# A change to a kernel

A Trainium2 kernel in raw Bass. Each change is traced through the code before it is run; then its result is given, and at the end why.

## The inputs

The reference program's inputs, by name, type and shape:

~~~text
x: float32 [1250, 512]
src: int32 [41250]
dst: int32 [41250]
L0_gnn_W1: float32 [512, 1024]
L0_gnn_att_src1: float32 [8, 128]
L0_gnn_att_dst1: float32 [8, 128]
L0_gnn_b1: float32 [1024]
L0_gnn_W2: float32 [1024, 512]
L0_gnn_att_src2: float32 [8, 64]
L0_gnn_att_dst2: float32 [8, 64]
L0_gnn_b2: float32 [512]
L1_gnn_Wq: float32 [2, 512, 512]
L1_gnn_bq: float32 [2, 512]
L1_gnn_Wk: float32 [2, 512, 512]
L1_gnn_Wv: float32 [2, 512, 512]
L1_gnn_Wo: float32 [2, 512, 512]
L1_gnn_bo: float32 [2, 512]
L1_gnn_W1: float32 [2, 256, 512]
L1_gnn_b1: float32 [2, 256]
L1_gnn_W2: float32 [2, 512, 256]
L1_gnn_b2: float32 [2, 512]
L1_gnn_g1: float32 [2, 512]
L1_gnn_beta1: float32 [2, 512]
L1_gnn_g2: float32 [2, 512]
L1_gnn_beta2: float32 [2, 512]
L1_gnn_ln_g: float32 [512]
L1_gnn_ln_b: float32 [512]
~~~

## The kernel

This version passes the check below. Parts that the changes do not touch are left out, as marked.

~~~python
import itertools
import math
from contextlib import ExitStack, contextmanager
import concourse.bass as bass
from concourse import mybir
ALU = mybir.AluOpType
ACT = mybir.ActivationFunctionType
AX_X = mybir.AxisListType.X
F32 = mybir.dt.float32
F32R = mybir.dt.float32r
F16 = mybir.dt.float16
BF16 = mybir.dt.bfloat16
# ... lines 13 to 50 left out
def wait_item(eng, sem, step, ago=0):
# ... lines 52 to 60 left out
class Kernel:
# ... lines 62 to 70 left out
    def sb(self, name, shape, dt=F32):
        return self.ctx.enter_context(self.nc.sbuf_tensor(name, shape, dt))
    def sem(self, name):
        self.stage_sems.append(self.nc.alloc_semaphore(name))
        return self.stage_sems[-1]
# ... lines 76 to 87 left out
def stage_front(k, ends, x_cols, w, w_turned, atts, x_sb, gat, a_src_rows, log_rows):
    nc, P, T, N, E, H = k.nc, k.P, k.T, k.N, k.E, k.H
    G, R, W, RING, SUMS = k.groups, k.reach, k.span, 40, 3
# ... lines 91 to 96 left out
    CH = M // H
    DST = 32
# ... lines 99 to 115 left out
    with k.stage("stage_front") as ctx:
        def sb(what, shape, dt=F32):
            return ctx.enter_context(nc.sbuf_tensor(f"{what}_fr", shape, dt))
# ... lines 119 to 161 left out
        block = ctx.enter_context(nc.Block("front"))
# ... lines 163 to 225 left out
        def _(pool):
            pool.memset(k.ident[:], 0.0).then_inc(zeroed, 1)
            pool.memset(att_blocks[:], 0.0).then_inc(att_zeroed, 1)
            pool.iota(group_base[:], [[k.P, k.groups]], base=0, channel_multiplier=0,
                      allow_small_or_imprecise_dtypes=True).then_inc(based, 1)
            pool.iota(k.node_row[:], [[1, N]], base=0, channel_multiplier=0,
                      allow_small_or_imprecise_dtypes=True).then_inc(based, 1)
            pool.wait_ge(zeroed, 1)
            pool.affine_select(out=k.ident[:], in_=k.ident[:], compare_op=ALU.not_equal, fill=1.0,
                               base=0, pattern=[[-1, 128]], channel_multiplier=1).then_inc(ident_made, 1)
            pool.memset(k.ones[:], 1.0).then_inc(ident_made, 1)
            pool.memset(k.ones_row[:], 1.0).then_inc(ident_made, 1)
        @block.vector
        def _(dve):
# ... lines 240 to 270 left out
            def hots(g):
# ... lines 272 to 276 left out
                for a, b in ring_runs(lo, hi):
                    made = dve.tensor_tensor(offset_hot[:, a % RING:a % RING + b - a].rearrange("p r (j w) -> p r j w", w=2),
# ... lines 279 to 438 left out
        def _(pe):
# ... lines 440 to 448 left out
            def weigh_atts():
                pe.wait_ge(w_turned_loaded, 16)
                pe.wait_ge(att_placed, 1)
                for head in range(H):
                    made = pe.matmul(wa_rows_bank, att_blocks[:, head * (DST + H):(head + 1) * (DST + H)], w_turned_sb[:, head],
# ... lines 454 to 513 left out
def stage_count_all(k):
    nc, P, T, N = k.nc, k.P, k.T, k.N
    name = "count_all"
    R = divisor(k.chunks, 8)
    groups = k.chunks // R
    batches = [(R * b // 3, R * (b + 1) // 3) for b in range(3)]
    with k.stage("stage_count_all") as ctx:
# ... lines 521 to 528 left out
        block = ctx.enter_context(nc.Block(name))
# ... lines 530 to 532 left out
        def _(dve):
            dve.sem_inc(hot_free, R)
            with dve.Fori(0, T) as t:
                with dve.Fori(0, groups) as g:
                    for r in range(R):
                        c = k.pad_left + g * R + r
                        dve.wait_ge(hot_free, (t * groups + g) * R + r + 1)
                        dve.tensor_scalar(src_hot[:, r], k.node_row[0:P, :], k.end_cols[:, 0, bass.ds(c, 1)], None,
                                          ALU.is_equal).then_inc(src_ready, 1)
        @block.tensor
        def _(pe):
            def group(t, slot, g, first, last):
                for r in range(R):
                    pe.wait_ge(src_ready, (t * groups + g) * R + r + 1)
                    pe.wait_ge(dst_ready, (t * groups + g) * R + r + 1)
                    for a, n in pieces(N):
                        product = pe.matmul(sums(slot, a, n), dst_hot[:, r], src_hot[:, r, a:a + n],
                                            start=first and r == 0, stop=last and r == R - 1)
                    product.then_inc(hot_free, 1)
            def tile(t, slot):
                pe.wait_ge(sums_free, t + 1)
                group(t, slot, 0, True, False)
                with pe.Fori(1, groups - 1) as g:
                    group(t, slot, g, False, False)
                group(t, slot, groups - 1, False, True)
            with pe.Fori(0, T // 2) as i:
                tile(i * 2, 0)
                tile(i * 2 + 1, 1)
        @block.scalar
        def _(act):
            act.sem_inc(sums_free, 2)
            def group(t, g):
                done = (t * groups + g) * R
                for b in range(len(batches) + 1):
                    if b < len(batches):
                        lo, hi = batches[b]
                        for r in range(lo, hi):
                            act.activation(distance[:, r], k.node_row[0:P, bass.ds(t * P, P)], ACT.Abs,
                                           bias=k.minus_targets[:, bass.ds(k.pad_left + g * R + r, 1)]).then_inc(distance_done, 1)
# ... lines 572 to 596 left out
def stage_logs(k, log_rows):
    nc, P, T, N = k.nc, k.P, k.T, k.N
    with k.stage("stage_logs") as ctx:
        logs = ctx.enter_context(nc.sbuf_tensor("logs", [P, 2, N], F32))
# ... lines 601 to 613 left out
        block = ctx.enter_context(nc.Block("logs"))
# ... lines 615 to 617 left out
        def _(sp):
            sp.wait_ge(rows_done, T)
            for t in range(T):
                own = slice(t * P, (t + 1) * P)
                sp.dma_start(log_rows[own, own], plain_diag[:, t]).then_inc(diag_stored, 16)
            sp.wait_ge(diag_stored, 16 * T)
        @block.gpsimd
        def _(pool):
            pool.memset(least[:], LEAST_COUNT).then_inc(least_set, 1)
            pool.sem_inc(tile_done, 2)
            with pool.Fori(0, T // 2) as i:
                for slot in range(2):
                    t = i * 2 + slot
                    pool.wait_ge(tile_done, t + 1)
                    pool.tensor_tensor(loop_counts[:, slot], diag(t), k.ident[0:P, 0:P], ALU.add).then_inc(loops_added, 1)
        @block.scalar
        def _(act):
            act.preload_act_table_set(EXP_LN)
            act.wait_ge(least_set, 1)
            def step(s):
                wait_item(act, rows_done, s, ago=2)
                act.activation(logs[:, s.slot], k.log_counts[:, s.item, :], ACT.Ln, bias=least[:])
                act.wait_ge(tile_done, s.item + 1)
                wait_item(act, loops_added, s)
                act.activation(loop_logs[:, s.slot], loop_counts[:, s.slot], ACT.Ln, bias=least[:]).then_inc(logs_ready, 1)
            run_steps(act, T, 0, step)
        @block.vector
        def _(dve):
            def step(s):
                last = s.back(2)
                if last.live():
                    wait_item(dve, rows_done, last)
                    dve.tensor_tensor(diag(last.item), loop_logs[:, last.slot], loop_fence[:, last.slot], ALU.min
                                      ).then_inc(tile_done, 1)
                if s.live():
                    dve.tensor_scalar(fence[:, s.slot], k.log_counts[:, s.item, :], -0.5, -2 * NO_EDGE, ALU.add, ALU.mult)
                m = s.back(1)
                if m.live():
                    wait_item(dve, fences_ready, m)
                    wait_item(dve, logs_ready, m)
                    block_at = bass.ds(m.item * P, P)
                    dve.tensor_tensor(plain_diag[:, m.item, :], logs[:, m.slot, block_at], fence[:, m.slot, block_at], ALU.min)
                    dve.tensor_tensor(k.log_counts[:, m.item, :], logs[:, m.slot], fence[:, m.slot], ALU.min
                                      ).then_inc(rows_done, 1)
                if s.live():
                    wait_item(dve, loops_added, s)
                    dve.tensor_scalar(loop_fence[:, s.slot], loop_counts[:, s.slot], -0.5, -2 * NO_EDGE, ALU.add, ALU.mult
                                      ).then_inc(fences_ready, 1)
            run_steps(dve, T, 2, step)
class GatBuffers:
    def __init__(self, k, ctx, hidden):
# ... lines 669 to 678 left out
        ctx.enter_context(nc.sbuf_tensor("gat_room", [128, sum(sizes) // 4], F32))
# ... lines 680 to 683 left out
        self.rows = self.at("rows1", [P, T, hidden], F32, self.ROWS)
# ... lines 685 to 692 left out
def stage_gat(k, gat, w2, bias1, atts, bias2, x, a_src_rows, log_rows, turned_w, next_w, next_source):
# ... lines 694 to 703 left out
    A = gat.EARLY
# ... lines 705 to 711 left out
    CH = (gat.hidden // H, w2.shape[1] // H)
    with k.stage("stage_gat") as ctx:
        def sb(what, shape, dt=F32):
            return ctx.enter_context(nc.sbuf_tensor(f"{what}_gat", shape, dt))
# ... lines 716 to 744 left out
        max_done, early_exp_done, logs_done, shift_done, added, stats_done, moments_done, spread_done, deviation_done, \
            next_loaded, next_high_done, next_low_done = (
# ... lines 747 to 767 left out
        block = ctx.enter_context(nc.Block("gat"))
# ... lines 769 to 851 left out
        def _(pe):
# ... lines 853 to 860 left out
            def weigh(u):
# ... lines 862 to 865 left out
                for i in range(T):
                    rows = gat.h1[0:P, head // 4, i, head % 4 * CH[0]:(head % 4 + 1) * CH[0]]
# ... lines 868 to 947 left out
        def _(act):
# ... lines 949 to 1004 left out
            def bend(t):
# ... lines 1006 to 1012 left out
                for c in range(K):
                    made = act.activation(y_slots[t % 2][:, c], x_bank(t, c), ACT.Relu, bias=bias_cols[:, c:c + 1])
# ... lines 1015 to 1021 left out
            def save_src(t):
                act.wait_ge(a_turned, t + 1)
                act.copy(a_src_t[:, own_cols(t)], a_bank(t))
                act.activation(a_low_t[:, own_cols(t)], a_bank(t), ACT.Copy, scale=NEG_SLOPE).then_inc(a_saved, 1)
            def save_spread(j):
# ... lines 1027 to 1029 left out
                act.activation(gat.pair[0:P, 0, 1, a:b], spread_bank(j), ACT.Copy, scale=NEG_SLOPE).then_inc(spread_saved, 1)
# ... lines 1031 to 1077 left out
        def _(pool):
            for c in range(NEXT):
                pool.wait_ge(next_high_done, c + 1)
                pool.tensor_tensor(next_w[2][:, c], next_w[0][:, c], next_w[1][:, c].bitcast(F32), ALU.subtract).then_inc(next_low_done, 1)
        @block.vector
        def _(dve):
            def ramp(u):
# ... lines 1085 to 1097 left out
                dve.scalar_tensor_tensor(probs[:, u % PROBS], gat.pair[0:P, head % 2, 0], (gat.gap1, gap2)[layer][:, t, head:head + 1],
                                         gat.pair[0:P, head % 2, 1], ALU.add, ALU.max).then_inc(ramp_done, 1)
            def mask(u):
                t = place(u)[2]
                dve.wait_ge(ramp_done, u + 1)
                dve.tensor_tensor_reduce(probs[:, u % PROBS], probs[:, u % PROBS], k.log_counts[:, t],
                                         -1.0, -FLOOR, ALU.add, ALU.min, neg_max[:, column(u)]).then_inc(masked, 1)
            def safe(u):
                dve.wait_ge(exp_done, u + 1)
                dve.tensor_scalar(sums_safe[:, column(u)], sums[:, column(u)], TINY, None, ALU.add).then_inc(sum_safe, 1)
# ... lines 1108 to 1110 left out
            def safe_pair(u):
                both = slice(u % COLUMNS, u % COLUMNS + 2)
                dve.wait_ge(exp_done, u + 2)
                dve.tensor_scalar(sums_safe[:, both], sums[:, both], TINY, None, ALU.add).then_inc(sum_safe, 2)
# ... lines 1115 to 1150 left out
            def lower_w(c):
                dve.wait_ge(w_high_done, c + 1)
                dve.tensor_tensor(w_low[:, c], w_rows[:, c], w_high[:, c].bitcast(F32), ALU.subtract).then_inc(w_low_done, 1)
# ... lines 1154 to 1157 left out
            def shift_early():
# ... lines 1159 to 1161 left out
                dve.tensor_tensor(early_shift[:], early_max[:], early_logs[:], ALU.subtract).then_inc(shift_done, 1)
# ... lines 1163 to 1169 left out
            def spread_early():
# ... lines 1171 to 1174 left out
                dve.tensor_scalar(early_spread[:], gat.moments[:, :, 1], EPS, None, ALU.add).then_inc(spread_done, 1)
# ... lines 1176 to 1182 left out
            def weigh_atts(t):
# ... lines 1184 to 1188 left out
                for i, (weighed, done) in enumerate(((src_weighed, src_done), (dst_weighed, dst_done))):
                    if t >= 1:
                        dve.wait_ge(done, t)
                    dve.tensor_tensor(h_att[:, i], h2[:, t], att_rows[:, i], ALU.mult).then_inc(weighed, 1)
                    dve.wait_ge(weighed, t + 1)
                    dve.tensor_reduce(a_all[:, t, i], h_att[:, i].rearrange("p (h c) -> p h c", h=H), AX_X, ALU.add
                                      ).then_inc(done, 1)
# ... lines 1196 to 1204 left out
            dve.tensor_scalar(gap2[:], a_all[:, :, 1], 1.0 - NEG_SLOPE, None, ALU.mult).then_inc(gap_done, 1)
            attend(1)
class LayerBuffers:
    def __init__(self, k, ctx, gat, base, hidden):
        nc, P, T, N, D, H = k.nc, k.P, k.T, k.N, k.D, k.H
        C, W, CH = D // 128, 2 * P, D // H
        F = hidden // 128
# ... lines 1212 to 1214 left out
        self.k_halves = base
# ... lines 1216 to 1219 left out
        self.y, self.v_rows = gat.ROWS, gat.ROWS + gat.HALF
        self.q_first = gat.ROWS + 2 * gat.HALF
        self.wq = self.q_first + 8 * H * W
# ... lines 1223 to 1231 left out
        ctx.enter_context(nc.sbuf_tensor("layer_room", [128, (self.e + 8 * D - base) // 4], F32))
    def at(self, name, shape, dt, place):
        return self.nc.alloc_sbuf_tensor_at(name, shape, dt, offset=place)
    def halves(self, name, ins, outs, place):
        high = self.at(f"{name}_high", [128, ins, outs], F32R, place)
        low = self.at(f"{name}_low", [128, ins, outs], F32R, place + 4 * ins * outs)
        rows = self.at(f"{name}_rows", [128, ins, outs], F32, place + 4 * ins * outs)
        return rows, high, low
def three_passes(pe, out, x_high, x_low, w_high, w_low, first, last):
    pe.matmul(out, w_high, x_high, start=first, stop=False)
# ... lines 1242 to 1248 stand in the diff
    SCALE = float(CH) ** -0.5
    closing = k.layer == 0
    A = gat.EARLY
    LATE = range(A, T)
    with k.stage(f"stage_qkv{k.layer}") as ctx:
        def sb(what, shape, dt=F32):
            return ctx.enter_context(nc.sbuf_tensor(f"{what}_qkv{k.layer}", shape, dt))
# ... lines 1256 to 1261 left out
        bias, scaled_bias = sb("bias", [128, C]), sb("scaled_bias", [128, C])
        bias_loaded, bias_scaled, high_done, low_done, q_summed, k_summed, v_summed, q_saved, q_high_done, \
            q_low_done, k_high_done, k_low_done, v_saved = (
                k.sem(f"{what}_qkv{k.layer}") for what in ("bias_loaded", "bias_scaled", "high_done", "low_done", "q_summed",
                                                  "k_summed", "v_summed", "q_saved", "q_high_done", "q_low_done",
# ... lines 1267 to 1272 stand in the diff
        if closing:
            e = at("e", [P, 2, D], F32, places.e)
            neg_max, sums, shift, logs_of = (sb(what, [P, T]) for what in ("neg_max", "sums", "shift", "logs_of"))
            stats, moments = sb("stats", [P, T - A, 6]), sb("moments", [P, T - A, 2])
            spread, deviation, inverse = (sb(what, [P, T - A]) for what in ("spread", "deviation", "inverse"))
            max_done, exp_done, logs_done, shift_done, added, stats_done, moments_done, spread_done, deviation_done, \
# ... lines 1279 to 1282 left out
        block = ctx.enter_context(nc.Block(f"qkv{k.layer}"))
# ... lines 1284 to 1297 left out
        def nodes(s):
            return slice(s * W, (s + 1) * W)
        def k_at(rows, odd, s):
            return k_halves[own(rows)].rearrange("p (c odd) n -> p odd c n", odd=2)[:, odd][:, :, nodes(s)]
        @block.sync
        def _(sp):
            for j in range(loaded, 3):
                for c in range(C):
                    sp.dma_start(weights[j][0][:, c], sources[j][c * 128:(c + 1) * 128, :]).then_inc(w_loaded[j][c], 16)
                if j == loaded:
                    sp.dma_start(bias[:], bq.rearrange("(c p) -> p c", p=128), allow_slow_non_contiguous=True
                                 ).then_inc(bias_loaded, 16)
            if loaded == 3:
                sp.dma_start(bias[:], bq.rearrange("(c p) -> p c", p=128), allow_slow_non_contiguous=True
                             ).then_inc(bias_loaded, 16)
            def store_rows(t):
                sp.wait_ge(normed, t + 1)
                for a, b in row_parts(P):
                    sp.dma_start(x_rows[t * P + a:t * P + b, :], gat.y[a:b, t, :]).then_inc(rows_stored, 16)
# ... lines 1317 to 1321 left out
            def store_q(r):
                sp.wait_ge(q_low_done, r + 1)
                for odd in range(2):
                    for half in range(2):
                        sp.dma_start(q_rows.rearrange("r c (pair odd) half n -> r odd half c pair n", odd=2)[r, odd, half],
                                     q_out[own(odd), half].bitcast(F32)).then_inc(k.q_stored, 16)
            def load_logs(t):
                for a, b in row_parts(P):
                    sp.dma_start(logs[a:b, t], log_rows[t * P + a:t * P + b, :]).then_inc(prefetched, 16)
            if closing:
                for t in range(A):
                    store_rows(t)
            store_k(0)
            store_q(0)
            if closing:
# ... lines 1337 to 1342 stand in the diff
            store_q(1)
            sp.wait_ge(k.q_stored, 64)
            for copy in range(2):
                sp.dma_start(q_first[own(copy)].bitcast(F32), q_rows[0]).then_inc(prefetched, 16)
            store_k(2)
            store_q(2)
            if closing:
# ... lines 1350 to 1365 left out
        def _(pe):
# ... lines 1367 to 1376 left out
            def by_columns(i, s):
                _, high, low = weights[i]
# ... lines 1379 to 1383 left out
                for o in range(C):
                    for c in range(C):
                        if s == i == o == 0:
                            pe.wait_ge(low_done, c + 1)
                        total = three_passes(pe, product(i, o), x_high[:, s % 2, c], x_low[:, s % 2, c],
                                             high[:, c, o * 128:(o + 1) * 128], low[:, c, o * 128:(o + 1) * 128],
                                             c == 0, c == C - 1)
                total.then_inc((k_summed, q_summed)[i], 1)
            def by_rows(s):
                _, high, low = weights[2]
# ... lines 1394 to 1396 left out
                for t in range(2):
                    for c in range(C):
                        xh, xl = (v[:, s % 2, c, t * P:(t + 1) * P] for v in (x_high, x_low))
                        for i, (v, w) in enumerate(((xh, high), (xh, low), (xl, high))):
                            total = pe.matmul(v_bank(t), v, w[:, c, :], start=c == 0 and i == 0, stop=c == C - 1 and i == 2)
                total.then_inc(v_summed, 1)
            if closing:
                turn(0)
                turn(1)
            for s in range(CHUNKS):
                by_columns(0, s)
                if closing and s == 0:
# ... lines 1409 to 1411 left out
                if closing and s == 1:
                    turn(4)
                    turn(5)
                if closing and s == 2:
# ... lines 1416 to 1418 left out
                if closing and s == 1:
                    turn(6)
                    turn(7)
        @block.scalar
        def _(act):
            def cut_x(s):
                if s >= 2:
# ... lines 1426 to 1431 stand in the diff
                    act.copy(x_high[:, s % 2], x[:, :, nodes(s)]).then_inc(high_done, C)
            def cut_w(j):
                rows, high, _ = weights[j]
                for c in range(C):
                    if j >= loaded:
                        act.wait_ge(w_loaded[j][c], 16)
                    act.copy(high[:, c], rows[:, c]).then_inc(w_high_done, 1)
# ... lines 1439 to 1443 left out
            def save_q(s):
# ... lines 1445 to 1449 left out
                for o in range(C):
                    saved = act.activation(q[:, o], product(1, o), ACT.Identity, bias=scaled_bias[:, o:o + 1], scale=SCALE)
# ... lines 1452 to 1456 left out
            def save_v(s):
                act.wait_ge(v_summed, s + 1)
                for t in range(2):
                    saved = act.copy(v_rows[:, s * 2 + t, :], v_bank(t))
# ... lines 1461 to 1513 left out
                    save_q(s)
                    if s + 2 < CHUNKS:
                        cut_x(s + 2)
                    save_v(s)
            for s in range(CHUNKS - 2, CHUNKS):
# ... lines 1519 to 1524 stand in the diff
                for c in range(C if s == 0 else 0):
                    dve.wait_ge(high_done, c + 1)
                    dve.tensor_tensor(x_low[:, 0, c], x[:, c, nodes(0)], x_high[:, 0, c].bitcast(F32), ALU.subtract
                                      ).then_inc(low_done, 1)
                if s > 0:
                    dve.wait_ge(high_done, (s + 1) * C)
                    dve.tensor_tensor(x_low[:, s % 2], x[:, :, nodes(s)], x_high[:, s % 2].bitcast(F32), ALU.subtract
                                      ).then_inc(low_done, C)
            def lower_w(j):
                rows, high, low = weights[j]
                for c in range(C):
                    dve.wait_ge(w_high_done, (j - ready) * C + c + 1)
                    dve.tensor_tensor(low[:, c], rows[:, c], high[:, c].bitcast(F32), ALU.subtract).then_inc(w_low_done, 1)
            def scale_bias():
                dve.wait_ge(bias_loaded, 16)
                dve.tensor_scalar(scaled_bias[:], bias[:], SCALE, None, ALU.mult).then_inc(bias_scaled, 1)
            def cut_k(s):
# ... lines 1542 to 1544 left out
                for odd in range(2):
                    cut = dve.tensor_tensor(like_banks(k_low[own(odd), s % 2]), by_feature(0)[own(odd)],
                                            like_banks(k_at(odd, odd, s).bitcast(F32)), ALU.subtract)
                cut.then_inc(k_low_done, 1)
            def cut_q(s):
                dve.wait_ge(q_high_done, s + 1)
                dve.tensor_tensor(q_out[:, 1], q[:], q_out[:, 0].bitcast(F32), ALU.subtract).then_inc(q_low_done, 1)
            def top(t):
                dve.tensor_reduce(neg_max[:, t:t + 1], gat.g[:, t], AX_X, ALU.max, negate=True).then_inc(max_done, 1)
            def add(t):
                dve.scalar_tensor_tensor(gat.y[:, t], gat.g[:, t], shift[:, t:t + 1], gat.y[:, t], ALU.add, ALU.add).then_inc(added, 1)
# ... lines 1556 to 1558 left out
            def measure_late():
                dve.wait_ge(logs_done, 1)
                dve.wait_ge(max_done, len(LATE))
                dve.tensor_tensor(shift[:, A:T], neg_max[:, A:T], logs_of[:, A:T], ALU.subtract).then_inc(shift_done, 1)
# ... lines 1563 to 1572 left out
                dve.tensor_scalar(spread[:], moments[:, :, 1], EPS, None, ALU.add).then_inc(spread_done, 1)
# ... lines 1574 to 1577 left out
            def normalise(t):
                if t < A:
                    mean, scale = gat.moments[:, t, 0:1], gat.inverse[:, t:t + 1]
                else:
                    mean, scale = moments[:, t - A, 0:1], inverse[:, t - A:t - A + 1]
                dve.tensor_scalar(gat.y[:, t], gat.y[:, t], mean, scale, ALU.subtract, ALU.mult).then_inc(normed, 1)
# ... lines 1584 to 1623 left out
def stage_attend(k, places, q_rows, q_first, k_halves, v_rows, logs, log_rows, weights, sources, att, x_rows, ln_b, x_biased):
    nc, P, T, N, D, H = k.nc, k.P, k.T, k.N, k.D, k.H
    CH = D // H
# ... lines 1627 to 1636 left out
    RING = 4
    biased = k.layer == 0
    with k.stage("stage_attend") as ctx:
        def sb(what, shape, dt=F32):
            return ctx.enter_context(nc.sbuf_tensor(f"{what}_att{k.layer}", shape, dt))
# ... lines 1642 to 1655 left out
        for rows, high, low in weights:
# ... lines 1657 to 1661 left out
        block = ctx.enter_context(nc.Block(f"attend{k.layer}"))
# ... lines 1663 to 1673 left out
        def _(sp):
            def load_q(r):
# ... lines 1676 to 1679 left out
                for copy in range(2):
                    sp.dma_start(q[r % 2][copy * CH:(copy + 1) * CH].bitcast(F32), q_rows[r]).then_inc(q_loaded[r % 2], 16)
            def load_logs(t):
                sp.wait_ge(masked, (t - KEPT + 1) * H)
                for a, b in row_parts(P):
                    sp.dma_start(logs[a:b, t % KEPT], log_rows[t * P + a:t * P + b, :]).then_inc(logs_loaded[t % KEPT], 16)
            def load_x(i):
                sp.wait_ge(x_stored, 32 * i)
                for a, b in row_parts(P):
                    sp.dma_start(x_tile[a:b], x_rows[i * P + a:i * P + b, :]).then_inc(x_loaded, 16)
# ... lines 1690 to 1692 left out
            for r in range(T // 2):
# ... lines 1694 to 1697 left out
                if r == 1:
                    for (rows, _, _), source in zip(weights, sources):
                        sp.dma_start(rows[:], source).then_inc(rows_loaded, 16)
# ... lines 1701 to 1708 left out
        def _(pool):
            if biased:
                pool.wait_ge(bias_loaded, 16)
            for i in range(T if biased else 0):
                pool.wait_ge(x_loaded, 32 * (i + 1))
                pool.tensor_tensor(x_tile[:], x_tile[:], bias_rows[:], ALU.add).then_inc(x_added, 1)
# ... lines 1715 to 1764 left out
        def _(act):
            act.preload_act_table_set(EXP_LN)
            def exponential(u):
                act.wait_ge(masked, u + 1)
                act.activation(probs[:, u % SLOTS], probs[:, u % SLOTS], ACT.Exp, scale=-1.0,
                               bias=neg_max[:, column(u)], accum_out=sums[:, column(u)]).then_inc(exp_done, 1)
# ... lines 1771 to 1780 left out
            def cut_w(i):
                rows, high, _, a, b = cuts[i]
# ... lines 1783 to 1803 left out
        def _(dve):
            def mask(u):
                t = tile_of(u)
                if t >= KEPT and u % H == 0:
                    dve.wait_ge(logs_loaded[t % KEPT], 32 * (t // KEPT))
                dve.wait_ge(scored, u + 1)
                if u >= SLOTS:
                    dve.wait_ge(piece_turned, (u - SLOTS + 1) * PIECES)
                dve.tensor_tensor_reduce(probs[:, u % SLOTS], scores, logs[:, t % KEPT],
                                         -1.0, -FLOOR, ALU.add, ALU.min, neg_max[:, column(u)]).then_inc(masked, 1)
            def safe(u):
                dve.wait_ge(exp_done, u + 1)
                dve.tensor_scalar(sums_safe[:, column(u)], sums[:, column(u)], TINY, None, ALU.add).then_inc(sum_safe, 1)
            def divide(u):
                dve.wait_ge(sum_safe, u + 1)
                dve.reciprocal(inverse[:, column(u)], sums_safe[:, column(u)]).then_inc(inverted, 1)
                dve.wait_ge(inverted, u + 1)
                dve.tensor_scalar(probs[:, u % SLOTS], probs[:, u % SLOTS], inverse[:, column(u)], None, ALU.mult
                                  ).then_inc(divided, 1)
            def lower_w(i):
                rows, high, low, a, b = cuts[i]
                dve.wait_ge(w_high_done, i + 1)
                dve.tensor_tensor(low[:, a:b], rows[:, a:b], high[:, a:b].bitcast(F32), ALU.subtract).then_inc(w_low_done, 1)
            mask(0)
            for u in range(UNITS):
                if u + 1 < UNITS:
                    mask(u + 1)
                safe(u)
                divide(u)
                if u - 8 in range(CUT_AT, CUT_AT + 4 * len(cuts), 4):
                    lower_w((u - 8 - CUT_AT) // 4)
def stage_tail(k, places, att, x_cols, weights, bo, b1, b2, norms, y, out, next_weights, next_sources, x_biased,
               ln_g):
    nc, P, T, N, D = k.nc, k.P, k.T, k.N, k.D
    C, F = D // 128, b1.shape[0] // 128
    W, CHUNKS = 2 * P, T // 2
    with k.stage("stage_tail") as ctx:
        def sb(what, shape, dt=F32):
            return ctx.enter_context(nc.sbuf_tensor(f"{what}_tl{k.layer}", shape, dt))
# ... lines 1843 to 1849 left out
        next_loaded = [k.sem(f"next_loaded{j}_tl{k.layer}") for j in range(len(next_weights))]
        next_high_done, next_low_done = k.sem(f"next_high_done_tl{k.layer}"), k.sem(f"next_low_done_tl{k.layer}")
        bias_o, bias1, bias2 = sb("bias_o", [128, C]), sb("bias1", [128, F]), sb("bias2", [128, C])
# ... lines 1853 to 1856 left out
        scale, shift = k.norm_scale, k.norm_shift
        closing = not next_weights
# ... lines 1859 to 1872 left out
        block = ctx.enter_context(nc.Block(f"tail{k.layer}"))
        def nodes(s):
            return slice(s % CHUNKS * W, (s % CHUNKS + 1) * W)
# ... lines 1876 to 1885 left out
        def _(sp):
            sp.dma_start(bias_o[:], bo.rearrange("(c p) -> p c", p=128), allow_slow_non_contiguous=True).then_inc(bias_loaded, 16)
            for i in range(CHUNKS):
                sp.dma_start(y[:, :, nodes(i)], x_cols.rearrange("(c p) n -> p c n", p=128)[:, :, nodes(i)]).then_inc(x_loaded[i], 16)
            for v, w in ((bias1, b1), (bias2, b2)):
                sp.dma_start(v[:], w.rearrange("(c p) -> p c", p=128), allow_slow_non_contiguous=True).then_inc(gains_loaded, 16)
            for i, pair in enumerate(norms):
                for v, w in zip((gain, beta), pair):
                    sp.dma_start(v[:, i], w.rearrange("(c p) -> p c", p=128), allow_slow_non_contiguous=True
                                 ).then_inc(gains_loaded, 16)
            for j, ((rows, _, _), source) in enumerate(zip(next_weights, next_sources)):
                sp.dma_start(rows[:], source.rearrange("(c p) o -> p c o", p=128)).then_inc(next_loaded[j], 16)
            if closing:
                sp.dma_start(k.ln_gain[:], ln_g.rearrange("(o d) -> o d", o=1).to_broadcast([128, D])).then_inc(k.ln_gain_loaded, 16)
                for i in range(CHUNKS):
                    for a, b in row_parts(P):
                        sp.dma_start(k.x1[a:b, 2 * i:2 * i + 2],
                                     x_biased.rearrange("(t p) d -> p t d", p=P)[a:b, 2 * i:2 * i + 2]).then_inc(k.x1_loaded[i], 16)
            for loaded in next_loaded:
                sp.wait_ge(loaded, 16)
# ... lines 1906 to 1955 left out
        def _(act):
            def cut(s):
# ... lines 1958 to 1966 left out
                for c in range(C if s == 0 else 0):
                    act.copy(in_high[:, 0, c], source[:, c, nodes(0)]).then_inc(high_done, 1)
                if s > 0:
                    act.copy(in_high[:, s % 2], source[:, :, nodes(s)]).then_inc(high_done, C)
            def cut_normed(c):
# ... lines 1972 to 1975 left out
                act.copy(in_high[:, CHUNKS % 2, c], y[:, c, nodes(0)]).then_inc(high_done, 1)
            def begin_second():
# ... lines 1978 to 1980 left out
                for c in range(C // 2):
                    act.activation(y[:, c, nodes(0)], y[:, c, nodes(0)], ACT.Identity, bias=shift[:, 0, c:c + 1],
                                   scale=scale[:, 0, c:c + 1]).then_inc(own_normed, 1)
# ... lines 1984 to 1993 left out
            def bend(s):
# ... lines 1995 to 1998 left out
                for c in range(F):
                    saved = act.activation(f[:, c], hidden(s, c), ACT.Relu, bias=bias1[:, c:c + 1])
# ... lines 2001 to 2005 left out
            def cut_next(c):
                rows, high, _ = next_weights[0]
                if c == 0:
                    act.wait_ge(next_loaded[0], 16)
                act.copy(high[:, c], rows[:, c]).then_inc(next_high_done, 1)
# ... lines 2011 to 2015 left out
            for c in range(C if next_weights else 0):
                cut_next(c)
            begin_second()
            for s in range(CHUNKS, 2 * CHUNKS):
                if s + 1 < 2 * CHUNKS:
                    cut(s + 1)
                bend(s)
            deviate_last()
# ... lines 2024 to 2030 stand in the diff
            for s in range(CHUNKS + 1, 2 * CHUNKS):
                for c in range(C):
                    if s == CHUNKS + 1 and c == C // 2:
                        pool.wait_ge(shift_done, 2)
# ... lines 2035 to 2040 stand in the diff
                source = att if s < CHUNKS else y
                for c in range(C if s == 0 else 0):
                    dve.wait_ge(high_done, c + 1)
                    dve.tensor_tensor(in_low[:, 0, c], source[:, c, nodes(0)], in_high[:, 0, c].bitcast(F32), ALU.subtract
                                      ).then_inc(low_done, 1)
                if s > 0:
                    dve.wait_ge(high_done, (s + 1) * C)
                    dve.tensor_tensor(in_low[:, s % 2], source[:, :, nodes(s)], in_high[:, s % 2].bitcast(F32), ALU.subtract
                                      ).then_inc(low_done, C)
            def add(s, c, bias):
                if c == 0 and s < CHUNKS:
                    dve.wait_ge(x_loaded[s], 16)
                dve.wait_ge(summed, s * C + c + 1)
                cols = y[:, c, nodes(s)]
                dve.scalar_tensor_tensor(cols, result(c), bias[:, c:c + 1], cols, ALU.add, ALU.add).then_inc(added, 1)
# ... lines 2056 to 2063 stand in the diff
                        measure(s, c - 1)
            def lower_normed(c):
                dve.wait_ge(high_done, CHUNKS * C + c + 1)
                dve.tensor_tensor(in_low[:, CHUNKS % 2, c], y[:, c, nodes(0)], in_high[:, CHUNKS % 2, c].bitcast(F32), ALU.subtract
                                  ).then_inc(low_done, 1)
            def spread_half(h):
                for c in range(C)[half(h)]:
                    dve.wait_ge(measured, (CHUNKS - 1) * C + c + 1)
                    done = dve.bn_aggr(moments[:, 0, c], stats[:, 0, c].rearrange("p i v -> p (i v)"))
                done.then_inc(moments_done, 1)
                dve.wait_ge(moments_done, h + 1)
                dve.tensor_scalar(spread[:, 0, half(h)], moments[:, 0, half(h), 1], EPS, None, ALU.add).then_inc(spread_done, 1)
            def shift_half(h):
# ... lines 2077 to 2081 left out
                dve.tensor_tensor(scale[:, 0, half(h)], inverse[:, 0, half(h)], gain[:, 0, half(h)], ALU.mult).then_inc(scale_done, 1)
                dve.wait_ge(scale_done, h + 1)
                dve.tensor_tensor(moved[:, 0, half(h)], moments[:, 0, half(h), 0], scale[:, 0, half(h)], ALU.mult).then_inc(moved_done, 1)
                dve.wait_ge(moved_done, h + 1)
                dve.tensor_tensor(shift[:, 0, half(h)], beta[:, 0, half(h)], moved[:, 0, half(h)], ALU.subtract).then_inc(shift_done, 1)
            def gather_first_norm():
                s = CHUNKS - 1
                add(s, 0, bias_o)
                measure(s, 0)
                add(s, 1, bias_o)
                measure(s, 1)
                spread_half(0)
                add(s, 2, bias_o)
                measure(s, 2)
                shift_half(0)
                add(s, 3, bias_o)
# ... lines 2098 to 2103 left out
                for c in (2, 3):
                    dve.tensor_scalar(y[:, c, nodes(0)], y[:, c, nodes(0)], scale[:, 0, c:c + 1], shift[:, 0, c:c + 1],
                                      ALU.mult, ALU.add).then_inc(first_normed, 1)
                lower_normed(2)
                lower_normed(3)
            def last_norm():
                for c in range(C):
                    dve.wait_ge(measured, (2 * CHUNKS - 1) * C + c + 1)
                    done = dve.bn_aggr(moments[:, 1, c], stats[:, 1, c].rearrange("p i v -> p (i v)"))
                done.then_inc(moments_done, 1)
                dve.wait_ge(moments_done, 3)
                dve.tensor_scalar(spread[:, 1], moments[:, 1, :, 1], EPS, None, ALU.add).then_inc(spread_done, 1)
# ... lines 2116 to 2118 left out
                dve.tensor_tensor(scale[:, 1], inverse[:, 1], gain[:, 1], ALU.mult).then_inc(scale_done, 1)
                dve.wait_ge(scale_done, 3)
                dve.tensor_tensor(moved[:, 1], moments[:, 1, :, 0], scale[:, 1], ALU.mult).then_inc(moved_done, 1)
                dve.wait_ge(moved_done, 3)
                dve.tensor_tensor(shift[:, 1], beta[:, 1], moved[:, 1], ALU.subtract).then_inc(shift_done, 1)
                dve.wait_ge(shift_done, 3)
# ... lines 2125 to 2134 stand in the diff
            for s in range(CHUNKS - 1):
# ... lines 2136 to 2157 stand in the diff
    W = 2 * P
    GROUPS = T // 2
    RING = 8
    with k.stage("stage_final") as ctx:
        def sb(what, shape, dt=F32):
            return ctx.enter_context(nc.sbuf_tensor(f"{what}_fin", shape, dt))
# ... lines 2164 to 2175 left out
        block = ctx.enter_context(nc.Block("final"))
# ... lines 2177 to 2182 left out
        def nodes(i):
            return slice(i * W, (i + 1) * W)
        @block.sync
        def _(sp):
            for t in range(T):
                sp.wait_ge(normed, t + 1)
                for a, b in row_parts(P):
                    sp.dma_start(out[t * P + a:t * P + b, :], z[a:b, t, :]).then_inc(out_stored, 16)
            sp.wait_ge(out_stored, 32 * T)
        @block.tensor
        def _(pe):
            def turn(t):
                pe.wait_ge(scaled, t // 2 * C + C // 2)
                if t == 0:
                    pe.wait_ge(scaled_first, C // 2)
                if t >= RING:
                    pe.wait_ge(gained, t - RING + 1)
                for c in range(C):
                    block_t = pe.transpose(z_bank(t)[:, c * 128:(c + 1) * 128], cols[:, c, t * P:(t + 1) * P], k.ident[:])
                block_t.then_inc(turned, 1)
            for t in range(T):
                turn(t)
        @block.scalar
        def _(act):
            def scale_cols(i):
                for c in range(0 if i else C // 2, C):
                    act.activation(cols[:, c, nodes(i)], y[:, c, nodes(i)], ACT.Identity, bias=k.norm_shift[:, 1, c:c + 1],
                                   scale=k.norm_scale[:, 1, c:c + 1]).then_inc(scaled, 1)
            def deviate(r, i):
                act.wait_ge(spread_done[r], i + 1)
                act.activation(pair(deviation, r, i), pair(spread, r, i), ACT.Sqrt).then_inc(deviation_done[r], 1)
            def normalise(i):
                act.wait_ge(centred, i + 1)
                for t in tiles(i):
                    act.activation(z[:, t], z[:, t], ACT.Identity, bias=centre[:, t:t + 1], scale=inverse[:, 1, t:t + 1]
                                   ).then_inc(normed, 1)
            scale_cols(0)
            scale_cols(1)
            deviate(0, 0)
            for i in range(GROUPS):
                if i + 1 < GROUPS:
                    deviate(0, i + 1)
                if i + 2 < GROUPS:
                    scale_cols(i + 2)
                if i >= 1:
                    normalise(i - 1)
                deviate(1, i)
            normalise(GROUPS - 1)
        @block.vector
        def _(dve):
            def spread_out(r, i):
                dve.wait_ge(stats_done, done["stats"])
# ... lines 2235 to 2237 left out
                dve.wait_ge(moments_done, done["moments"])
# ... lines 2239 to 2267 left out
            def centres(i):
                invert(1, i)
                dve.wait_ge(inverse_done[1], i + 1)
                dve.scalar_tensor_tensor(centre[:, 2 * i:2 * i + 2], moments[:, 1, 2 * i:2 * i + 2, 0], -1.0,
                                         pair(inverse, 1, i), ALU.mult, ALU.mult).then_inc(centred, 1)
            done = {"stats": 0, "moments": 0}
            for c in range(C // 2):
                dve.tensor_scalar(cols[:, c, nodes(0)], y[:, c, nodes(0)], k.norm_scale[:, 1, c:c + 1],
                                  k.norm_shift[:, 1, c:c + 1], ALU.mult, ALU.add).then_inc(scaled_first, 1)
# ... lines 2277 to 2284 left out
def build(nc, **a):
    src, dst, x = a["src"], a["dst"], a["x"]
    k = Kernel(nc, x, src)
    P, T, N, D, H = k.P, k.T, k.N, k.D, k.H
    with k.ctx:
# ... lines 2290 to 2303 left out
        log_rows = k.dram("log_rows", [N, N])
        x_rows = k.dram("x_rows", [N, D])
        x_cols = k.dram("x_cols", [D, N])
        x_biased = k.dram("x_biased", [N, D])
        with ExitStack() as gat_ctx:
            gat = GatBuffers(k, gat_ctx, hidden)
            with ExitStack() as edge_ctx:
# ... lines 2311 to 2321 left out
                k.minus_targets = edge_ctx.enter_context(nc.sbuf_tensor("minus_targets", [P, k.chunk_cols], F32))
                k.end_cols = edge_ctx.enter_context(nc.sbuf_tensor("end_cols", [P, 2, k.chunk_cols], F32))
                stage_front(k, a["ends_by_place"], a["x_by_feature"], a["L0_gnn_W1"],
                            a["L0_gnn_W1_by_output"], (a["L0_gnn_att_src1_by_channel"], a["L0_gnn_att_dst1_by_channel"]),
                            feature_cols, gat, a_src_rows, log_rows)
                found = nc.values_load(k.edges_found[0:1, 0:1], min_val=0, max_val=k.E)
                with nc.If(found < k.E):
# ... lines 2329 to 2332 left out
                    stage_logs(k, log_rows)
            w = {name: a[f"L1_gnn_{name}"] for name in ("Wq", "Wk", "Wv", "Wo", "W1", "W2", "bq", "bo", "b1", "b2",
# ... lines 2335 to 2338 left out
            stage_gat(k, gat, a["L0_gnn_W2"], a["L0_gnn_b1"], (a["L0_gnn_att_src2"], a["L0_gnn_att_dst2"]), a["L0_gnn_b2"],
                      a["x"], a_src_rows, log_rows, feature_place, next_w, w["Wk"][0].rearrange("(c p) o -> p c o", p=128))
        logs_ctx.close()
        C, CH = D // 128, D // H
        F = w["b1"].shape[1] // 128
        layers = w["Wq"].shape[0]
        q_rows = k.dram("q_rows", [T // 2, CH, H, 2, 2 * P])
        k.norm_scale, k.norm_shift = k.sb("norm_scale", [128, 2, D // 128]), k.sb("norm_shift", [128, 2, D // 128])
        with ExitStack() as ctx:
# ... lines 2348 to 2363 stand in the diff
                             [w[name][layer].rearrange("(c p) o -> p c o", p=128) for name in ("Wo", "W1", "W2")],
                             feature_cols, x_rows, a["L1_gnn_ln_b"], x_biased)
                stage_tail(k, places, feature_cols, x_cols, weights, w["bo"][layer], w["b1"][layer], w["b2"][layer],
                           ((w["g1"][layer], w["beta1"][layer]), (w["g2"][layer], w["beta2"][layer])), y, feature_cols,
                           inputs[layer + 1] if layer + 1 < layers else (), sources[-1], x_biased, a["L1_gnn_ln_g"])
        stage_final(k, feature_cols, y, a["out"])
INPUTS = ("x", "src", "dst") + tuple(f"L0_gnn_{name}" for name in (
    "W1", "att_src1", "att_dst1", "b1", "W2", "att_src2", "att_dst2", "b2")) + tuple(f"L1_gnn_{name}" for name in (
        "Wq", "bq", "Wk", "Wv", "Wo", "bo", "W1", "b1", "W2", "b2", "g1", "beta1", "g2", "beta2", "ln_g", "ln_b"))
# ... lines 2373 to 2399 left out
~~~

## The check

Each version is built for the chip and then run in the instruction-level simulator with its race detector on. The run must end, and the outputs must be finite and agree with the reference within bounds. A version can fail by a data race, a semaphore race, a deadlock, NaN or inf, wrong values, a read of memory that it has not written, or a refusal by the build. The simulator fills memory that was never written with NaN and refuses most reads of bytes that still belong to an earlier tile.

## Change 1, to the kernel above

~~~diff
--- before.py
+++ after.py
@@ -1242,7 +1242,7 @@
     pe.matmul(out, w_high, x_low, start=False, stop=False)
     return pe.matmul(out, w_low, x_high, start=False, stop=last)
 def stage_qkv(k, places, x, x_cols, sources, weights, ready, loaded, bq, q_rows, q_first, k_halves, v_rows, logs, log_rows,
-              gat, x_rows):
+              gat, x_rows, y):
     nc, P, T, N, D, H = k.nc, k.P, k.T, k.N, k.D, k.H
     C, CH = D // 128, D // H
     W, CHUNKS = 2 * P, T // 2
@@ -1267,6 +1267,7 @@
                                                   "k_high_done", "k_low_done", "v_saved"))
         k.q_stored = nc.alloc_semaphore(f"q_stored{k.layer}")
         k_stored = [k.sem(f"k_stored{slot}_qkv{k.layer}") for slot in range(2)]
+        x_normed = k.sem(f"x_normed_qkv{k.layer}")
         x_stored, prefetched = k.sem(f"x_stored_qkv{k.layer}"), k.sem(f"prefetched_qkv{k.layer}")
         w_loaded = [[k.sem(f"w_loaded{j}_{c}_qkv{k.layer}") for c in range(C)] for j in range(3)]
         w_high_done, w_low_done = k.sem(f"w_high_done_qkv{k.layer}"), k.sem(f"w_low_done_qkv{k.layer}")
@@ -1337,6 +1338,7 @@
                 for t in LATE:
                     store_rows(t)
             else:
+                sp.wait_ge(x_normed, CHUNKS - 1)
                 load_logs(0)
                 load_logs(1)
             store_k(1)
@@ -1426,6 +1428,8 @@
                     act.wait_ge(v_summed, s - 1)
                 if closing:
                     act.wait_ge(cols_saved, 2 * s + 2)
+                elif s >= 1:
+                    act.wait_ge(x_normed, s)
                 for c in range(C if s == 0 else 0):
                     act.copy(x_high[:, 0, c], x[:, c, nodes(0)]).then_inc(high_done, 1)
                 if s > 0:
@@ -1519,6 +1523,13 @@
                 save_k(s)
                 save_q(s)
                 save_v(s)
+        @block.gpsimd
+        def _(pool):
+            for s in range(CHUNKS if closing else 1, CHUNKS):
+                for c in range(C):
+                    made = pool.tensor_scalar(x[:, c, nodes(s)], y[:, c, nodes(s)], k.norm_scale[:, 1, c:c + 1],
+                                              k.norm_shift[:, 1, c:c + 1], ALU.mult, ALU.add)
+                made.then_inc(x_normed, 1)
         @block.vector
         def _(dve):
             def lower_x(s):
@@ -2024,7 +2035,7 @@
             if not closing:
                 act.wait_ge(shift_done, 3)
             for c in range(C // 2, 0 if closing else C):
-                act.activation(out[:, c], y[:, c], ACT.Identity, bias=shift[:, 1, c:c + 1], scale=scale[:, 1, c:c + 1])
+                act.activation(out[:, c, nodes(0)], y[:, c, nodes(0)], ACT.Identity, bias=shift[:, 1, c:c + 1], scale=scale[:, 1, c:c + 1])
         @block.gpsimd
         def _(pool):
             pool.wait_ge(shift_done, 1)
@@ -2035,6 +2046,10 @@
                     made = pool.tensor_scalar(y[:, c, nodes(s)], y[:, c, nodes(s)], scale[:, 0, c:c + 1], shift[:, 0, c:c + 1],
                                               ALU.mult, ALU.add)
                 made.then_inc(normed, 1)
+            for c in range(C if next_weights else 0):
+                rows, high, low = next_weights[0]
+                pool.wait_ge(next_high_done, c + 1)
+                pool.tensor_tensor(low[:, c], rows[:, c], high[:, c].bitcast(F32), ALU.subtract).then_inc(next_low_done, 1)
         @block.vector
         def _(dve):
             def cut(s):
@@ -2056,8 +2071,8 @@
             def measure(s, c):
                 dve.wait_ge(added, s * C + c + 1)
                 dve.bn_stats(stats[:, s // CHUNKS, c, s % CHUNKS, :], y[:, c, nodes(s)]).then_inc(measured, 1)
-            def gather(s, bias):
-                for c in range(C + 1):
+            def gather(s, bias, done=0):
+                for c in range(done, C + 1):
                     if c < C:
                         add(s, c, bias)
                     if c > 0:
@@ -2125,10 +2140,6 @@
             def lower_f(s):
                 dve.wait_ge(f_high_done, s - CHUNKS + 1)
                 dve.tensor_tensor(f_low[:, s % 2], f[:], f_high[:, s % 2].bitcast(F32), ALU.subtract).then_inc(f_low_done, 1)
-            def lower_next(c):
-                rows, high, low = next_weights[0]
-                dve.wait_ge(next_high_done, c + 1)
-                dve.tensor_tensor(low[:, c], rows[:, c], high[:, c].bitcast(F32), ALU.subtract).then_inc(next_low_done, 1)
             cut(0)
             cut(1)
             dve.wait_ge(bias_loaded, 16)
@@ -2136,22 +2147,20 @@
                 gather(s, bias_o)
                 if s + 2 < CHUNKS:
                     cut(s + 2)
-                elif next_weights and s == CHUNKS - 2:
-                    lower_next(0)
             gather_first_norm()
             cut(CHUNKS + 1)
             for s in range(CHUNKS, 2 * CHUNKS):
+                if s == 2 * CHUNKS - 1:
+                    add(s - 1, 0, bias2)
                 lower_f(s)
                 if s + 2 < 2 * CHUNKS:
                     cut(s + 2)
                 if s > CHUNKS:
-                    gather(s - 1, bias2)
-                if next_weights and s < CHUNKS + C - 1:
-                    lower_next(s - CHUNKS + 1)
+                    gather(s - 1, bias2, int(s == 2 * CHUNKS - 1))
             gather(2 * CHUNKS - 1, bias2)
             last_norm()
             for c in range(0 if closing else C // 2):
-                dve.tensor_scalar(out[:, c], y[:, c], scale[:, 1, c:c + 1], shift[:, 1, c:c + 1], ALU.mult, ALU.add)
+                dve.tensor_scalar(out[:, c, nodes(0)], y[:, c, nodes(0)], scale[:, 1, c:c + 1], shift[:, 1, c:c + 1], ALU.mult, ALU.add)
 def stage_final(k, cols, y, out):
     nc, P, T, N, D = k.nc, k.P, k.T, k.N, k.D
     C = D // 128
@@ -2348,16 +2357,18 @@
             places = LayerBuffers(k, ctx, gat, nc.sbuf_base + (-nc.sbuf_base) % 32, F * 128)
             inputs = [[next_w if (layer, name) == (0, "wk") else places.halves(f"{name}{layer}", C, D, place)
                        for name, place in (("wk", places.wk), ("wq", places.wq), ("wv", places.wv))] for layer in range(layers)]
+            y = None
             for layer in range(layers):
                 k.layer = layer
                 sources = [[w[name][i] for name in ("Wk", "Wq", "Wv")] for i in range(layer, min(layer + 2, layers))]
                 k_halves = places.at(f"k_halves{layer}", [2 * CH, H, N], F32R, places.k_halves)
                 v_rows = places.at(f"v_rows{layer}", [P, T, D], F32, places.v_rows)
+                last_y = y
                 y = places.at(f"logs_or_y{layer}", [128, C, N], F32, places.y)
                 logs = y[0:P]
                 q_first = places.at(f"q_first{layer}", [2 * CH, H, 2, 2 * P], F32R, places.q_first)
                 stage_qkv(k, places, feature_cols, x_cols, sources[0], inputs[layer], 1, 3 if layer else 1,
-                          w["bq"][layer], q_rows, q_first, k_halves, v_rows, logs, log_rows, gat, x_rows)
+                          w["bq"][layer], q_rows, q_first, k_halves, v_rows, logs, log_rows, gat, x_rows, last_y)
                 weights = [places.halves(f"{name}{layer}", ins, outs, place) for name, ins, outs, place in (
                     ("wo", C, D, places.wo), ("w1", C, F * 128, places.w1), ("w2", F, D, places.w2))]
                 stage_attend(k, places, q_rows, q_first, k_halves, v_rows, logs, log_rows, weights,
~~~

### Trace

1. The diff, hunk by hunk.
   - `stage_qkv` gains the parameter `y`.
   - A semaphore `x_normed` is created through `k.sem`.
   - SP, in the branch that is not closing, waits `x_normed >= CHUNKS - 1` before `load_logs(0)`.
   - ACT `cut_x(s)` waits `x_normed >= s` for s >= 1.
   - A new Pool program writes `x[:, c, nodes(s)]` from `y`, `k.norm_scale` and `k.norm_shift`.
   - In the tail, ACT and DVE write only `nodes(0)` of `out`.
   - Tail Pool takes over the subtraction into `next_weights[0]` low; `gather` gets a start index; DVE loses `lower_next`.
   - In the last DVE trip one `add` moves ahead of `lower_f`.
   - `build` hands the previous layer's `y` on as `last_y`.

2. Sizes. The calls `measure(s, 0)` to `add(s, 3, bias_o)` give C = 4 and D = 512. With x [1250, 512], the `turn` calls go with T = 10 and CHUNKS = 5, with W = 2P and N = 10P. The chunk loops below use s = 0..4.

3. Is every chunk of `x` written before it is read in layer 1? The layer 0 tail has `next_weights`, so its `closing` is False. ACT writes `out[:, 2..3, nodes(0)]` and DVE writes `out[:, 0..1, nodes(0)]`. That completes chunk 0. The new Pool loop runs `range(CHUNKS if closing else 1, CHUNKS)`. In `stage_qkv`, `closing` means layer 0, so layer 1 runs s = 1, 2, 3, 4 with c = 0..3. All five chunks have a writer.

4. Layer 0 passes `last_y = None`. Its Pool range is `range(5, 5)`, so the body never subscripts None, and neither new wait is taken. ACT uses the `closing` arm and SP keeps `store_rows`. For layer 1, `last_y = y` is taken before `y` is rebound, so Pool reads through `logs_or_y0`.

5. Counts on `x_normed`: the last c of each s increments once, giving 1, 2, 3, 4. ACT for s = 1 needs 1, for s = 2 needs 2, for s = 3 needs 3 and for s = 4 needs 4; SP needs 4. The increment sits on the fourth Pool instruction only. The GPSIMD page of the Trainium skill states that an instruction completes when all eight cores have finished, and that each core works through its own queue in order. The c = 3 completion therefore covers c = 0..2. No Pool instruction reads another core's partitions, so the warning about consecutive Pool instructions does not apply.

6. Does DVE `lower_x(s)` see the new bytes? It has no `x_normed` wait. It waits `high_done >= (s + 1) * C`; for s = 1 that is 8. ACT adds the second 4 with `act.copy(x_high[:, s % 2], x[:, :, nodes(s)])`, after its wait on `x_normed >= 1`. The chain Pool, ACT, DVE closes it. For s = 0 the chunk comes from the tail, one block earlier.

7. Does the log prefetch overwrite `y` while Pool still reads it? `logs_or_y1` lies at the same `places.y`, and `load_logs(0)` and `load_logs(1)` write `logs[a:b, t]`, that is columns c = 0 and 1 of partitions below P. SP passes `sp.wait_ge(x_normed, CHUNKS - 1)` first, so all sixteen Pool reads are complete. Later loads from SP come after the same wait.

8. Could another layer 1 buffer cover `y` while Pool reads? `v_rows` starts at ROWS + HALF. It needs T*D*4 = 20480 bytes and has `q_first` at ROWS + 2*HALF, so HALF is at least 20480 if the two do not overlap. `y` needs C*N*4 = 160P bytes, that is 20000. It ends before `v_rows`. `k_halves` starts at `base`. The places of `x_high`, `x_low`, `q` and `q_out` stand in left-out lines and remain unverified; the passing code keeps data in `y`'s place during part of this stage, though only the log tiles are visible.

9. Are there other readers of `x` in layer 1? The semaphore `x_stored` suggests a store of `x` to `x_cols`, which the next tail loads as its residual. The store is left out. The printed SP order has no such store before `store_k(0)` and `store_q(0)`. One placed after the new wait would find all of x complete. One placed on ACT cannot be judged here.

10. Can the new SP wait deadlock? Pool's loop waits for nothing, so `x_normed` reaches 4 whatever SP, ACT or PE do. `store_k(1)` is merely delayed.

11. Operands of the new Pool instruction: `y`, `x` and both [128, 1] scalars are F32 in SBUF, and the two scalars share a dtype. No PSUM is named. The form equals the tail's normalisation on Pool. Layer 0's DVE wrote `scale[:, 1]` and `shift[:, 1]`, which are the `k.norm_*` tensors, in an earlier block, and nothing printed rewrites them before layer 1's `last_norm`.

12. `next_weights` on Pool: `halves` puts `rows` and `low` at one address, so each subtraction is in place, element on element. ACT's `act.copy(high[:, c], rows[:, c])` must read first; Pool's wait `next_high_done >= c + 1` closes that. The load into `rows` precedes through ACT's `next_loaded[0]` wait. The removed DVE calls covered c = 0 and c = 1, 2, 3 (s = 5, 6, 7); the new loop covers 0..3, so `next_low_done` still totals 4. With the operands in SBUF and F32R output, this is the instruction of `stage_gat`'s Pool loop.

13. Can that Pool tail block? It follows the `normed` loop, so `normed` is already delivered. ACT issues `cut_next` before `begin_second` and needs nothing printed from `next_low_done`. No cycle appears. In the closing tail the range is 0.

14. The early `add`. At s = 9, DVE now does `add(8, 0, bias2)`, waiting `summed >= 33`, before `lower_f(9)`. Does the PE need `lower_f(9)` to give 33? The second product of chunk 8 needs f parts from `lower_f(8)`, done one trip earlier, and result banks freed by `gather(7)`, also done in trip 8. Chunk 9's second product would come after chunk 8's. PE order is partly left out, but an order computing chunk 9's hidden values first still ends before `lower_f(9)` is required. No cycle.

15. Then `gather(8, bias2, 1)` runs c = 1..4: adds 1, 2, 3 and measures 0..3. The `added` total and per-column order are unchanged: 33, 34, 35, 36. `measure(8, 0)` waits 33, already issued. The residual `y` of chunk 8 was read by `cut(8)` earlier: `high_done` shows ACT's part, and the wait `summed >= 33` covers DVE's own, since the PE waited for its `low_done` before the product counted there. The early write therefore meets no pending reader.

16. Weighing. The riskiest access is Pool's read of the old `y` beside SP's log loads into the same bytes; `sp.wait_ge(x_normed, CHUNKS - 1)` closes it. The write of `x` beside ACT and DVE is closed by `x_normed` and `high_done`. What remains open is the unseen store to `x_cols` and the unseen buffer places. The forecast is a pass.

Verdict before the run: it passes the check (chance of passing: 85 in 100).

### Result

The version passed the check. It also gave the right result on a Trainium2 chip.

## Why change 1 passed

A near version read memory that it had not written, or went out of bounds:

~~~text
RuntimeError: Attempt to read data for sbuf tensor logs_or_y1_16783 (id: 173) accessed memory that's potentially conflicting with
  - logs_or_y0_10451 (line 1234, 
~~~

From that version to this one:

~~~diff
--- before.py
+++ after.py
@@ -2358,4 +2358,5 @@
             inputs = [[next_w if (layer, name) == (0, "wk") else places.halves(f"{name}{layer}", C, D, place)
                        for name, place in (("wk", places.wk), ("wq", places.wq), ("wv", places.wv))] for layer in range(layers)]
+            y = None
             for layer in range(layers):
                 k.layer = layer
@@ -2363,9 +2364,10 @@
                 k_halves = places.at(f"k_halves{layer}", [2 * CH, H, N], F32R, places.k_halves)
                 v_rows = places.at(f"v_rows{layer}", [P, T, D], F32, places.v_rows)
+                last_y = y
                 y = places.at(f"logs_or_y{layer}", [128, C, N], F32, places.y)
                 logs = y[0:P]
                 q_first = places.at(f"q_first{layer}", [2 * CH, H, 2, 2 * P], F32R, places.q_first)
                 stage_qkv(k, places, feature_cols, x_cols, sources[0], inputs[layer], 1, 3 if layer else 1,
-                          w["bq"][layer], q_rows, q_first, k_halves, v_rows, logs, log_rows, gat, x_rows, y)
+                          w["bq"][layer], q_rows, q_first, k_halves, v_rows, logs, log_rows, gat, x_rows, last_y)
                 weights = [places.halves(f"{name}{layer}", ins, outs, place) for name, ins, outs, place in (
                     ("wo", C, D, places.wo), ("w1", C, F * 128, places.w1), ("w2", F, D, places.w2))]
~~~

The risky new access is layer 1's Pool read `y[:, c, nodes(s)]` in `stage_qkv`. `build` binds a new tensor at `places.y` for each layer, named `logs_or_y{layer}`. The values that Pool needs were left there by layer 0's tail, under the name `logs_or_y0`.

`last_y = y`, placed before `y` is rebound, hands `logs_or_y0` to `stage_qkv`. `y = None` serves layer 0, whose Pool range is `range(5, 5)`, so nothing subscripts None.

The near version passed the rebound `y`. Its message says that a read of `logs_or_y1` accessed memory potentially conflicting with `logs_or_y0`; the reading instruction is not named, but the two versions differ only in the handle passed as `y`, and its only printed use in `stage_qkv` is this Pool read. The rule comes from the check and the message: bytes belong to the tensor that wrote them, and most reads of them through a later tensor over the same place are refused. Both names have one place, shape and dtype, so a chip would likely read the same values in the near version (not run).

Sharing the place brings one further risk: layer 1's log loads land on the old `y`. `sp.wait_ge(x_normed, CHUNKS - 1)` holds `load_logs(0)` and `load_logs(1)` until `x_normed` is 4, when all 16 Pool instructions are complete. The reads of `x` are ordered by `act.wait_ge(x_normed, s)`, then `high_done` for DVE.

The trace in hindsight. Step 4 decided the case: it saw that `last_y` is taken before `y` is rebound and that Pool reads through `logs_or_y0`, the point where the near version failed. Step 7 closed the overwrite by the log loads, and step 16 ranked that access as the riskiest and did not weigh the naming.

Step 2 inferred sizes from the calls. Step 8 bounded HALF by assuming that `v_rows` and `q_first` do not overlap, and left the unseen buffer places open. Step 9 could not see the store to `x_cols`, and step 14 worked without the full PE order. The pass shows no fault in the simulator from any of these; the correct chip result agrees for the run made.

To carry over. When a change moves a read of a buffer into a later stage where a new tensor is bound to the same place, check that the read uses the handle under which the bytes were written, and that the new tensor's first writes wait for that read.
